# A change to a kernel

A Trainium2 kernel in raw Bass. Each change is traced through the code before it is run; then its result is given, and at the end why.

## The kernel

This version passes the check below. Parts that the changes do not touch are left out, as marked.

~~~python
import concourse.bass as bass
from concourse import mybir
from contextlib import ExitStack
F32 = mybir.dt.float32
F32R = mybir.dt.float32r
ALU = mybir.AluOpType
ACT = mybir.ActivationFunctionType
AX = mybir.AxisListType
P = 128
KIB = 1024
def gnn_lstm_kernel(nc, x, adj, W1, b1, g1, be1, W2, b2, g2, be2,
                    Wg0, bg0, Wg1, bg1, Wih, Whh, bih, bhh, out):
    B, N, D = x.shape
    TT = N // P
    HH = W1.shape[0] // P
    GB = 4
    NG = B // GB
    GC = GB * N
    BANK = 512
    CHUNKS = NG // 2
    CB = 2 * GB
    SKIP = Wih.shape[0]
    GATES = Wih.shape[1] // P
    RG = TT * GB
    EPS = 1e-5
    R_B1, R_G1, R_BE1 = 0, HH, 2 * HH
    R_B2, R_G2, R_BE2 = 3 * HH, 3 * HH + 1, 3 * HH + 2
    R_BIH = 3 * HH + 3
    R_BHH = R_BIH + SKIP * GATES
    ROWS = R_BHH + SKIP * GATES
    ctx = ExitStack()
    with ctx:
# ... lines 33 to 38 left out
        def at(name, shape, dt, offset):
            return nc.alloc_sbuf_tensor_at(name, shape, dt, offset=base + offset)
        NMAT = 2 * SKIP - 1
        HALF = NG // 2
        AT_X, AT_Z, AT_Z2, AT_WL, AT_Y, AT_S, AT_R, AT_SMALL = (
            k * KIB for k in (0, 32, 96, 128, 156, 164, 180, 196))
        x_row = at("x_row", [P, TT, B, D], F32, AT_X)
# ... lines 46 to 48 left out
        z2 = at("z2", [P, NG, GC], F32, AT_Z2)
        agg_hi = at("agg_hi", [P, 2, GC], F32R, AT_Z2)
        agg_lo = at("agg_lo", [P, 2, GC], F32R, AT_Z2 + 8 * KIB)
        ones = at("ones", [P, P], F32, AT_Z2 + 16 * KIB)
# ... lines 53 to 59 stand in the diff
        mid_hi = at("mid_hi", [P, HALF, BANK], F32R, AT_Z2)
        mid_lo = at("mid_lo", [P, HALF, BANK], F32R, AT_Z2 + 8 * KIB)
        cell = at("cell", [P, HALF, BANK], F32, AT_Z2 + 16 * KIB)
        o_row = at("o_row", [P, 2, TT, GB, D], F32, AT_Z2 + 24 * KIB)
        wl_hi = at("wl_hi", [P, NMAT, GATES, P], F32R, AT_WL)
        wl_lo = at("wl_lo", [P, NMAT, GATES, P], F32R, AT_WL + NMAT * 2 * KIB)
        normed = at("normed", [P, 2, TT, GB, D], F32, AT_Y)
        y_col = at("y_col", [P, 2, GC], F32, AT_Y)
        s_hi = at("s_hi", [P, 2, GC], F32R, AT_S)
        s_lo = at("s_lo", [P, 2, GC], F32R, AT_S + 8 * KIB)
# ... lines 70 to 85 stand in the diff
            t = at(name, shape, dt, small["at"])
            small["at"] += -(-row_bytes(shape) // 32) * 32
            return t
        ident = sb("ident", [P, P])
        ident_r = sb("ident_r", [P, P], F32R)
        adj_hi = sb("adj_hi", [P, TT, N], F32R)
        adj_lo = sb("adj_lo", [P, TT, N], F32R)
# ... lines 93 to 96 left out
        vec = sb("vec", [P, ROWS])
        lbias = sb("lbias", [P, SKIP * GATES])
        mv = sb("mv", [P, 3, 2])
        sc_a = sb("sc_a", [P, 3])
# ... lines 101 to 109 stand in the diff
        def both(first):
            return ps[:, first:first + 2, :].rearrange("p a c -> p (a c)")
        def sem(name):
            return ctx.enter_context(nc.semaphore(name))
        ld_adj, ld_w1, ld_w, ld_vec, ld_bg, ld_lstm = (sem(n) for n in ("ld_adj", "ld_w1", "ld_w", "ld_vec", "ld_bg", "ld_lstm"))
        ld_x = [sem(f"ld_x{c}") for c in range(CHUNKS)]
        x_landed = sem("x_landed")
        const_ready = sem("const_ready")
        setup_ps = sem("setup_ps")
        setup_sb = sem("setup_sb")
        rs_ps = sem("rs_ps")
        rs_read = sem("rs_read")
        ident_ready = sem("ident_ready")
        wl_ps, wl_head, wl_done = sem("wl_ps"), sem("wl_head"), sem("wl_done")
        step = sem("step")
# ... lines 125 to 131 stand in the diff
        y_ready, y_ps, x1_ready = sem("y_ready"), sem("y_ps"), sem("x1_ready")
        n_ready, n_head, n_tail = sem("n_ready"), sem("n_head"), sem("n_tail")
        agg2_ps, agg2_head, agg2_tail = (sem(n) for n in ("agg2_ps", "agg2_head", "agg2_tail"))
        r_ps, r_head, r_tail = sem("r_ps"), sem("r_head"), sem("r_tail")
        u_ps, u_head, u_tail = sem("u_ps"), sem("u_head"), sem("u_tail")
        h_ps, h_head, h_tail = sem("h_ps"), sem("h_head"), sem("h_tail")
        gates_ps = sem("gates_ps")
        ig_ready, f_ready, o_ready = sem("ig_ready"), sem("f_ready"), sem("o_ready")
        c_ready, tc_ready, h_done = sem("c_ready"), sem("tc_ready"), sem("h_done")
        out_ps, row_ready = sem("out_ps"), sem("row_ready")
        out_done = [sem(f"out_done{k}") for k in range(2)]
        STEPS = []
        for w in range(1, SKIP + 1):
            count = N // w
            parts = -(-count * GB // BANK)
            for s in range(w):
# ... lines 148 to 153 stand in the diff
            lo = first * w + s
            return v[:, lo:lo + (count - 1) * w + 1:w, :]
        block = ctx.enter_context(nc.Block())
        @block.sync
        def _(sp):
            def load_x(c):
                for t in range(TT):
                    sp.dma_start(x_row[:, t, c * CB:(c + 1) * CB, :],
                                 x[c * CB:(c + 1) * CB, t * P:(t + 1) * P, :].rearrange("b p d -> p b d")
                                 ).then_inc(ld_x[c], 16)
# ... lines 164 to 181 stand in the diff
                sp.dma_start(raw_l[:, SKIP + w - 1, :, :], Whh[w].rearrange("(q p) d -> p q d", p=P)).then_inc(ld_lstm, 16)
            sp.wait_ge(const_ready, 5)
# ... lines 184 to 192 stand in the diff
                for k in range(2):
                    sp.wait_ge(row_ready, 2 * i + k + 1)
                    for t in range(TT):
                        sp.dma_start(out[bass.ds(i * CB + k * GB, GB), t * P:(t + 1) * P, :].rearrange("b p d -> p b d"),
                                     o_row[:, k, t, :, :]).then_inc(out_done[k], 16)
            for k in range(2):
                sp.wait_ge(out_done[k], 16 * TT * (CHUNKS + 1))
        @block.gpsimd
        def _(pool):
# ... lines 202 to 205 left out
            pool.memset(raw_bg[:, :, :], 0.0).then_inc(const_ready, 1)
            pool.memset(ones[:, :], 1.0).then_inc(const_ready, 1)
            pool.memset(rs_rows[:, :].bitcast(F32), 0.0).then_inc(const_ready, 1)
            pool.memset(powers[:, :], -0.5).then_inc(const_ready, 1)
            pool.wait_ge(const_ready, 6)
            links = {"value": 0, "count": 0}
            def link(instruction):
                links["value"] = links["value"] + 1
                links["count"] += 1
                instruction.then_inc(pstep, 1)
                pool.wait_ge(pstep, links["value"])
            def root(n, dst, v):
# ... lines 218 to 257 stand in the diff
                for n in range(TT):
                    last = pe.transpose(ps[:, 0, m * N + n * P:m * N + (n + 1) * P],
                                        raw_a[:, n, m * P:(m + 1) * P], ident[:, :])
# ... lines 261 to 265 left out
            pe.wait_ge(setup_sb, 2)
            for m in range(TT):
                for n in range(TT):
                    last = pe.transpose(ps[:, 4, m * N + n * P:m * N + (n + 1) * P],
                                        a_norm[:, n, m * P:(m + 1) * P], ident[:, :])
            last.then_inc(setup_ps, 1)
# ... lines 272 to 284 stand in the diff
                        pe.wait_ge(z1_sb, 2 * (2 * i + k) + hh + 1)
                        for c in range(2):
                            cols = slice(c * BANK, (c + 1) * BANK)
# ... lines 288 to 290 left out
            pe.wait_ge(ld_vec, 16 * 8)
            pe.wait_ge(z1_sb, 2 + 2 * NG)
            pe.transpose(ps[:, 5, 0:ROWS], raw_v[:, :], ident[0:ROWS, 0:ROWS]).then_inc(setup_ps, 1)
# ... lines 294 to 321 left out
            def rows_again(k):
# ... lines 323 to 326 left out
                last.then_inc(y_ps, 1)
            for k in range(2):
                pe.wait_ge(y_ready, k + 1)
# ... lines 330 to 345 stand in the diff
                for k in range(2):
                    pe.wait_ge(agg2_tail, 2 * i + k + 1)
                    for c in range(2):
                        dst = ps[:, 2 * k + c, :]
# ... lines 350 to 352 left out
                        cols = slice(c * BANK, (c + 1) * BANK)
# ... lines 354 to 368 left out
                for k in range(2):
# ... lines 370 to 374 left out
                    for b in range(GB):
                        for m in range(TT):
                            cols = slice(b * N + m * P, b * N + (m + 1) * P)
                            last = three(ps[:, 4 + 2 * k + b // 2, (b % 2) * N:(b % 2 + 1) * N],
                                         s_hi[:, k, cols], s_lo[:, k, cols],
                                         adj_hi[:, m, :], adj_lo[:, m, :], False, m == TT - 1)
                    last.then_inc(h_ps, 1)
# ... lines 382 to 406 stand in the diff
                for t in range(TT):
                    for b in range(GB):
                        for part, v in enumerate(h_views):
# ... lines 410 to 470 stand in the diff
            def lstm_head(n, bank):
                act.wait_ge(wl_ps, n + 1)
                act.activation(wl_hi[:, n, :, :].rearrange("p q c -> p (q c)"), bank, ACT.Copy).then_inc(wl_head, 1)
# ... lines 474 to 481 left out
            for n in range(4, NMAT):
                lstm_head(n, ps[:, n % 4, :])
            act.wait_ge(bn2_ready, 1)
# ... lines 485 to 498 stand in the diff
                    act.activation(s_hi[:, k, :], both(2 * k), ACT.Copy).then_inc(agg2_head, 1)
                for k in range(2):
                    act.wait_ge(r_ps, 2 * i + k + 1)
                    act.activation(r_hi[:, k, :], both(2 * k), ACT.Relu).then_inc(r_head, 1)
                for k in range(2):
# ... lines 504 to 523 stand in the diff
            def tanh_c(u, q, cols):
                act.wait_ge(c_ready, u + 1)
# ... lines 526 to 557 stand in the diff
                instruction.then_inc(step, 1)
                dve.wait_ge(step, links["value"])
# ... lines 560 to 565 stand in the diff
                        last = dve.bn_stats(lnst[:, k, t * GB + b, :], x_row[:, t, i * CB + (k * GB + b), :])
                last.then_inc(st_ready, 1)
            def batchnorm_affine(n, stats, first, width, rows, done):
# ... lines 569 to 573 left out
                scale, shift_ = sc_a[:, first:first + width], sh_a[:, first:first + width]
                dve.tensor_scalar(v, var, EPS, None, ALU.add).then_inc(var_ready, 1)
# ... lines 576 to 596 left out
            dve.tensor_copy(adj_t[:, :, :].rearrange("p t n -> p (t n)"), ps[:, 0, :]).then_inc(setup_sb, 1)
            dve.wait_ge(setup_sb, 1)
            link(dve.reduce_sum(col, adj_t[:, :, :], axis=AX.X))
            link(dve.scalar_tensor_tensor(out=total, in0=row, scalar=1.0, in1=col, op0=ALU.add, op1=ALU.add))
            dve.tensor_tensor(total, total, diag, ALU.subtract).then_inc(var_ready, 1)
# ... lines 602 to 604 left out
                last = dve.tensor_tensor(a_norm[:, t, block_], a_norm[:, t, block_], ident[:, :], ALU.add)
            link(last)
            dve.wait_ge(root_ready, 1)
# ... lines 608 to 632 stand in the diff
                            dve.bn_stats(st1[:, hh, 2 * (2 * i + k) + c, :],
                                         z1[:, hh, 2 * i + k, c * BANK:(c + 1) * BANK]).then_inc(step, 1)
            with dve.Fori(0, CHUNKS - 1) as i:
# ... lines 636 to 638 left out
            dve.wait_ge(step, links["value"])
            batchnorm_affine(1, [st1[:, hh, :, :] for hh in range(HH)], 0, HH, (R_B1, R_G1, R_BE1), bn1_ready)
            dve.wait_ge(setup_ps, 5)
            dve.tensor_copy(w2_t[:, :, :], ps[:, 6, 0:HH * P].rearrange("p (k c) -> p k c", k=HH)).then_inc(setup_sb, 1)
            dve.wait_ge(rs_ps, 1)
            split(rs_r[:, :], rs_l[:, :], ps[:, 7, 0:N]).then_inc(rs_read, 1)
# ... lines 645 to 661 left out
            with dve.Fori(0, CHUNKS) as i:
                for k in range(2):
# ... lines 664 to 666 left out
                    for c in range(2):
                        dve.bn_stats(st2[:, 2 * (2 * i + k) + c, :],
                                     z2[:, 2 * i + k, c * BANK:(c + 1) * BANK]).then_inc(step, 1)
# ... lines 670 to 672 left out
            dve.wait_ge(step, links["value"])
            batchnorm_affine(2, [st2[:, :, :]], HH, 1, (R_B2, R_G2, R_BE2), bn2_ready)
            for n in range(4, NMAT):
                lstm_tail(n, ps[:, n % 4, :])
            def add_rows(i, k):
                dve.wait_ge(y_ps, 2 * i + k + 1)
# ... lines 679 to 710 stand in the diff
                                             in0=both(4 + 2 * k).rearrange("p (b t) -> p t b", b=GB), scalar=0.0,
                                             in1=head.bitcast(F32), op0=ALU.max, op1=ALU.subtract).then_inc(h_tail, 1)
            for k in range(2):
                add_rows(0, k)
# ... lines 715 to 721 stand in the diff
            PER_HALF = sum((3 if s else 2) for _, s, _, _ in STEPS) * HALF
            start = links["value"]
            with dve.Fori(0, 2) as half:
                links["value"] = half * PER_HALF + start
                def count(instruction):
                    links["value"] = links["value"] + 1
                    instruction.then_inc(step, 1)
                    return links["value"]
                def h_product(u, q, n):
                    _, _, _, windows = STEPS[n]
                    o_, tc_ = (gate[:, q, f, 0:windows * GB] for f in (3, 2))
                    dve.wait_ge(tc_ready, u + 1)
                    return count(dve.tensor_tensor(o_, o_, tc_, ALU.mult))
                def h_parts(q, n):
                    w, s, first, windows = STEPS[n]
                    h_ = gate[:, q, 3, 0:windows * GB]
                    if s < w - 1:
# ... lines 739 to 782 stand in the diff
                    for t, bank in enumerate(((0, 1), (2, 3), (1, 5), (1, 5))[q]):
# ... lines 784 to 789 stand in the diff
def kernel(**inputs):
    import numpy as _np
    import concourse.bacc as _bacc
# ... lines 793 to 800 left out
    shape = arrays["in_x_dram"].shape
# ... lines 802 to 805 left out
~~~

## The check

Each version is built for the chip and then run in the instruction-level simulator with its race detector on. The run must end, and the outputs must be finite and agree with the reference within bounds. A version can fail by a data race, a semaphore race, a deadlock, NaN or inf, wrong values, a read of memory that it has not written, or a refusal by the build. The simulator fills memory that was never written with NaN and refuses most reads of bytes that still belong to an earlier tile.

## Change 1, to the kernel above

~~~diff
--- before.py
+++ after.py
@@ -53,7 +53,13 @@
         rs_r = at("rs_r", [P, N], F32R, AT_Z2 + 17 * KIB)
         rs_l = at("rs_l", [P, N], F32R, AT_Z2 + 18 * KIB)
         bg_l = at("bg_l", [P, 2, P], F32R, AT_Z2 + 19 * KIB)
-        ahat_t = at("ahat_t", [P, TT, N], F32, AT_Z2 + 20 * KIB)
+        ahat_hi = at("ahat_hi", [P, TT, N], F32R, AT_Z2 + 20 * KIB)
+        ahat_lo = at("ahat_lo", [P, TT, N], F32R, AT_Z2 + 26 * KIB)
+        raw_2 = at("raw_2", [P, HH * P], F32, AT_Z2 + 28 * KIB)
+        raw_g = at("raw_g", [P, 2, D], F32, AT_Z2 + 29 * KIB)
+        raw_bg = at("raw_bg", [P, 2, D], F32, AT_Z2 + 30 * KIB)
+        raw_v = at("raw_v", [ROWS, D], F32, AT_Z2 + 31 * KIB)
+        normed2 = at("normed2", [P, 2, TT, GB, D], F32, AT_Z2)
         w1_hi = at("w1_hi", [P, HH, P], F32R, AT_Z2 + 22 * KIB)
         w1_lo = at("w1_lo", [P, HH, P], F32R, AT_Z2 + 23 * KIB)
         adj_t = at("adj_t", [P, TT, N], F32, AT_Z2 + 24 * KIB)
@@ -70,16 +76,15 @@
         r_hi = at("r_hi", [P, 2, GC], F32R, AT_R)
         r_lo = at("r_lo", [P, 2, GC], F32R, AT_R + 8 * KIB)
         gate = at("gate", [P, HALF, GATES, BANK], F32, AT_Y)
-        st1 = at("st1", [P, HH, 2 * NG, 6], F32, AT_S)
-        st2 = at("st2", [P, 2 * NG, 6], F32, AT_S + KIB)
-        w2_t = at("w2_t", [P, HH, P], F32, AT_S + 2 * KIB)
-        raw_a = at("raw_a", [P, TT, N], F32, AT_S + 3 * KIB)
-        a_norm = at("a_norm", [P, TT, N], F32, AT_S + 5 * KIB)
-        raw_1 = at("raw_1", [P, HH, D], F32, AT_S + 7 * KIB)
-        raw_2 = at("raw_2", [P, HH * P], F32, AT_S + 8 * KIB)
-        raw_g = at("raw_g", [P, 2, D], F32, AT_S + 9 * KIB)
-        raw_bg = at("raw_bg", [P, 2, D], F32, AT_S + 10 * KIB)
-        raw_v = at("raw_v", [ROWS, D], F32, AT_S + 11 * KIB)
+        st1 = at("st1", [P, HH, 2 * NG, 6], F32, AT_R + 15 * KIB)
+        st2 = at("st2", [P, 2 * NG, 6], F32, AT_Y)
+        w2_t = at("w2_t", [P, HH, P], F32, AT_R + 14 * KIB)
+        raw_a = at("raw_a", [P, TT, N], F32, AT_Z + 48 * KIB)
+        a_norm = at("a_norm", [P, TT, N], F32, AT_Z + 50 * KIB)
+        raw_1 = at("raw_1", [P, HH, D], F32, AT_Z + 52 * KIB)
+        ahat_t = at("ahat_t", [P, TT, N], F32, AT_Z + 54 * KIB)
+        lnst1 = at("lnst1", [P, CHUNKS, 2 * RG, 6], F32, AT_Z + 60 * KIB)
+        lnt1 = at("lnt1", [P, CHUNKS, 6, 2 * RG], F32, AT_Z + 62 * KIB)
         raw_l = at("raw_l", [P, NMAT, GATES, D], F32, AT_R)
         small = {"at": AT_SMALL}
         def sb(name, shape, dt=F32):
@@ -101,9 +106,11 @@
         sh_a = sb("sh_a", [P, 3])
         deg = sb("deg", [P, 5, TT])
         bnt = sb("bnt", [P, 4, HH])
-        powers = sb("powers", [P, RG])
+        powers = sb("powers", [P, 2 * RG])
         lnst = sb("lnst", [P, 2, RG, 6])
         lnt = sb("lnt", [P, 2, 6, RG])
+        rstd1 = sb("rstd1", [P, CHUNKS, 2 * RG])
+        shift1 = sb("shift1", [P, CHUNKS, 2 * RG])
         rstd = sb("rstd", [P, 2, RG])
         shift = sb("shift", [P, 2, RG])
         ps = ctx.enter_context(nc.psum_tensor("ps", [P, 8, BANK], F32))
@@ -125,7 +132,7 @@
         pstep = sem("pstep")
         var_ready, root_ready = sem("var_ready"), sem("root_ready")
         st_ready, stat_ready = sem("st_ready"), sem("stat_ready")
-        normed_ready, agg_ps, agg_head, agg_tail = (sem(n) for n in ("normed_ready", "agg_ps", "agg_head", "agg_tail"))
+        agg_ps, agg_head, agg_tail = (sem(n) for n in ("agg_ps", "agg_head", "agg_tail"))
         z1_ps, z1_sb = sem("z1_ps"), sem("z1_sb")
         bn1_ready, bn2_ready = sem("bn1_ready"), sem("bn2_ready")
         hid_ready, z2_ps, z2_sb = sem("hid_ready"), sem("z2_ps"), sem("z2_sb")
@@ -148,6 +155,12 @@
                 for c in range(parts):
                     STEPS.append((w, s, c * (count // parts), count // parts))
         UNITS = len(STEPS) * HALF
+        ORDER = [(q, r - q // 2) for r in range(len(STEPS) + 1) for q in range(HALF) if 0 <= r - q // 2 < len(STEPS)]
+        def done_before(half, p):
+            q, n = ORDER[p]
+            if n:
+                return half * UNITS + (UNITS + ORDER.index((q, n - 1)) + 1)
+            return half * UNITS + (ORDER.index((q, len(STEPS) - 1)) + 1)
         CARRIED = sum(s > 0 for _, s, _, _ in STEPS) * HALF
         def seq(t, g, w, s, first, count):
             v = t[:, g, :].rearrange("p (t b) -> p t b", b=GB)
@@ -164,18 +177,14 @@
             sp.dma_start(raw_a[:, :, :], adj.rearrange("(t p) m -> p t m", p=P)).then_inc(ld_adj, 16)
             load_x(0)
             sp.dma_start(raw_1[:, :, :], W1.rearrange("(k p) d -> p k d", p=P)).then_inc(ld_w1, 16)
-            load_x(1)
-            for row, v in ((R_B1, b1), (R_G1, g1), (R_BE1, be1)):
-                sp.dma_start(raw_v[row:row + HH, :], v.rearrange("(k p) -> k p", p=P)).then_inc(ld_vec, 16)
-            for row, v in ((R_B2, b2), (R_G2, g2), (R_BE2, be2)):
-                sp.dma_start(raw_v[row:row + 1, :], v.rearrange("(k p) -> k p", p=P)).then_inc(ld_vec, 16)
-            for row, v in ((R_BIH, bih), (R_BHH, bhh)):
-                sp.dma_start(raw_v[row:row + SKIP * GATES, :], v.rearrange("w (q p) -> (w q) p", p=P)).then_inc(ld_vec, 16)
+            for c in range(1, CHUNKS):
+                load_x(c)
+            for c in range(CHUNKS):
+                sp.wait_ge(ld_x[c], 16 * TT)
+                sp.sem_inc(x_landed, 1)
             sp.dma_start(raw_2[:, :], W2).then_inc(ld_w, 16)
             sp.dma_start(raw_g[:, 0, :], Wg0).then_inc(ld_w, 16)
             sp.dma_start(raw_g[:, 1, :], Wg1).then_inc(ld_w, 16)
-            for c in range(2, CHUNKS):
-                load_x(c)
             for w in range(SKIP):
                 sp.dma_start(raw_l[:, w, :, :], Wih[w].rearrange("(q p) d -> p q d", p=P)).then_inc(ld_lstm, 16)
             for w in range(1, SKIP):
@@ -184,9 +193,6 @@
             for q in (0, 32, 64):
                 for layer, v in ((0, bg0), (1, bg1)):
                     sp.dma_start(raw_bg[q:q + 1, layer, :], v.rearrange("(k p) -> k p", p=P)).then_inc(ld_bg, 16)
-            for c in range(CHUNKS):
-                sp.wait_ge(ld_x[c], 16 * TT)
-                sp.sem_inc(x_landed, 1)
             for k in range(2):
                 sp.sem_inc(out_done[k], 16 * TT)
             with sp.Fori(0, CHUNKS) as i:
@@ -218,40 +224,46 @@
                 pool.wait_ge(var_ready, n + 1)
                 pool.tensor_tensor(dst, v, powers[:, 0:v.shape[-1]], ALU.pow).then_inc(root_ready, 1)
             LN_LINKS = 4
-            def layernorm_stats(n, k):
-                even, odd = lnst[:, k, :, 1], lnst[:, k, :, 4]
-                mean2, diff, both_, sq, v4, less_mean2 = (lnt[:, k, t, :] for t in range(6))
+            def layernorm_stats(n, stats, temps, rstd_, shift_):
+                even, odd = stats[:, :, 1], stats[:, :, 4]
+                mean2, diff, both_, sq, v4, less_mean2 = temps
                 half_r = both_
                 pool.wait_ge(st_ready, n + 1)
                 pool.tensor_tensor(mean2, even, odd, ALU.add)
                 pool.tensor_tensor(diff, even, odd, ALU.subtract)
-                link(pool.tensor_tensor(both_, lnst[:, k, :, 2], lnst[:, k, :, 5], ALU.add))
+                link(pool.tensor_tensor(both_, stats[:, :, 2], stats[:, :, 5], ALU.add))
                 pool.tensor_tensor(sq, diff, diff, ALU.mult)
                 pool.tensor_scalar(less_mean2, mean2, -1.0, None, ALU.mult)
                 link(pool.tensor_scalar(v4, both_, 4.0 / D, 4.0 * EPS, ALU.mult, ALU.add))
                 link(pool.tensor_tensor(v4, v4, sq, ALU.add))
-                link(pool.tensor_tensor(half_r, v4, powers[:, :], ALU.pow))
-                pool.tensor_tensor(shift[:, k, :], less_mean2, half_r, ALU.mult)
-                pool.tensor_scalar(rstd[:, k, :], half_r, 2.0, None, ALU.mult).then_inc(stat_ready, 1)
-            def layernorm_groups(first):
-                start = links["value"]
-                with pool.Fori(0, CHUNKS) as i:
-                    for k in range(2):
-                        links["value"], links["count"] = i * (2 * LN_LINKS) + (start + k * LN_LINKS), 0
-                        layernorm_stats(2 * i + (first + k), k)
-                        assert links["count"] == LN_LINKS
-                links["value"] = start + NG * LN_LINKS
+                link(pool.tensor_tensor(half_r, v4, powers[:, 0:v4.shape[-1]], ALU.pow))
+                pool.tensor_tensor(shift_, less_mean2, half_r, ALU.mult)
+                pool.tensor_scalar(rstd_, half_r, 2.0, None, ALU.mult).then_inc(stat_ready, 1)
             root(0, deg[:, 4, :], deg[:, 3, :])
-            layernorm_groups(0)
+            for c in range(CHUNKS):
+                layernorm_stats(c, lnst1[:, c, :, :], [lnt1[:, c, t, :] for t in range(6)], rstd1[:, c, :], shift1[:, c, :])
             root(1, bnt[:, 1, 0:HH], bnt[:, 0, 0:HH])
             root(2, bnt[:, 1, 0:1], bnt[:, 0, 0:1])
-            layernorm_groups(NG)
+            start = links["value"]
+            with pool.Fori(0, CHUNKS) as i:
+                for k in range(2):
+                    links["value"], links["count"] = i * (2 * LN_LINKS) + (start + k * LN_LINKS), 0
+                    layernorm_stats(2 * i + (CHUNKS + k), lnst[:, k, :, :], [lnt[:, k, t, :] for t in range(6)],
+                                    rstd[:, k, :], shift[:, k, :])
+                    assert links["count"] == LN_LINKS
         @block.tensor
         def _(pe):
             def three(dst, w_hi, w_lo, m_hi, m_lo, start, stop):
                 pe.matmul(dst, w_hi, m_hi, start=start, stop=False, skip_group_check=True)
                 pe.matmul(dst, w_hi, m_lo, start=False, stop=False, skip_group_check=True)
                 return pe.matmul(dst, w_lo, m_hi, start=False, stop=stop, skip_group_check=True)
+            def aggregate(k, a_hi, a_lo, done):
+                for b in range(GB):
+                    for m in range(TT):
+                        rows = slice((m * GB + b) * D, (m * GB + b + 1) * D)
+                        last = three(ps[:, 2 * k + b // 2, (b % 2) * N:(b % 2 + 1) * N], s_hi[:, k, rows], s_lo[:, k, rows],
+                                     a_hi[:, m, :], a_lo[:, m, :], m == 0 and b % 2 == 0, m == TT - 1)
+                last.then_inc(done, 1)
             pe.wait_ge(const_ready, 5)
             pe.wait_ge(ld_adj, 16)
             for m in range(TT):
@@ -272,13 +284,9 @@
             pe.wait_ge(setup_sb, 3)
             with pe.Fori(0, CHUNKS) as i:
                 for k in range(2):
-                    pe.wait_ge(normed_ready, 2 * i + k + 1)
+                    pe.wait_ge(n_tail, 2 * i + k + 1)
                     pe.wait_ge(agg_tail, 2 * i + k + 1)
-                    for b in range(GB):
-                        for m in range(TT):
-                            last = pe.matmul(ps[:, 2 * k + b // 2, (b % 2) * N:(b % 2 + 1) * N],
-                                             normed[:, k, m, b, :], ahat_t[:, m, :], start=m == 0, stop=m == TT - 1)
-                    last.then_inc(agg_ps, 1)
+                    aggregate(k, ahat_hi, ahat_lo, agg_ps)
                 for k in range(2):
                     pe.wait_ge(agg_tail, 2 + 2 * i + k + 1)
                     for hh in range(HH):
@@ -330,16 +338,9 @@
                 rows_again(k)
             def graph_layers(i, more):
                 for k in range(2):
-                    pe.wait_ge(n_tail, 2 * i + k + 1)
-                    for b in range(GB):
-                        for m in range(TT):
-                            last = three(ps[:, 2 * k + b // 2, (b % 2) * N:(b % 2 + 1) * N],
-                                         s_hi[:, k, (m * GB + b) * D:(m * GB + b + 1) * D],
-                                         s_lo[:, k, (m * GB + b) * D:(m * GB + b + 1) * D],
-                                         adj_hi[:, m, :], adj_lo[:, m, :], m == 0 and b % 2 == 0, m == TT - 1)
-                    last.then_inc(agg2_ps, 1)
-                if more:
-                    for k in range(2):
+                    pe.wait_ge(n_tail, NG + 2 * i + k + 1)
+                    aggregate(k, adj_hi, adj_lo, agg2_ps)
+                    if more:
                         pe.wait_ge(y_ready, 2 * i + 2 + k + 1)
                         pe.wait_ge(h_tail, 2 * i + k + 1)
                         rows_again(k)
@@ -382,25 +383,24 @@
             with pe.Fori(0, CHUNKS - 1) as i:
                 graph_layers(i, True)
             graph_layers(CHUNKS - 1, False)
-            def unit(half, n, j, k):
+            def unit(half, p):
+                q, n = ORDER[p]
                 w, s, first, count = STEPS[n]
-                cols = count * GB
-                u = 2 * j + (half * UNITS + n * HALF + k)
-                g = 2 * j + (half * HALF + k)
+                cols, k, g = count * GB, q % 2, half * HALF + q
                 x_hi, x_lo = (seq(t, g, w, s, first, count) for t in (h_hi, h_lo))
-                order = (0, 2, 1, 3) if s else (0, 2, 3)
-                pe.wait_ge(o_ready, u + 1)
+                gates = (0, 2, 1, 3) if s else (0, 2, 3)
+                pe.wait_ge(o_ready, half * UNITS + p + 1)
                 if s == 0 and w > 1:
-                    pe.wait_ge(h_done, u + 1)
-                for q in order:
-                    last = three(ps[:, 4 * k + q, 0:cols], wl_hi[:, w - 1, q, :], wl_lo[:, w - 1, q, :],
+                    pe.wait_ge(h_done, done_before(half, p))
+                for f in gates:
+                    last = three(ps[:, 4 * k + f, 0:cols], wl_hi[:, w - 1, f, :], wl_lo[:, w - 1, f, :],
                                  x_hi, x_lo, True, s == 0)
                 if s:
-                    pe.wait_ge(h_done, u + 1)
-                    m_hi, m_lo = mid_hi[:, 2 * j + k, 0:cols], mid_lo[:, 2 * j + k, 0:cols]
-                    for q in order:
-                        last = three(ps[:, 4 * k + q, 0:cols], wl_hi[:, SKIP + w - 2, q, :],
-                                     wl_lo[:, SKIP + w - 2, q, :], m_hi, m_lo, False, True)
+                    pe.wait_ge(h_done, done_before(half, p))
+                    m_hi, m_lo = mid_hi[:, q, 0:cols], mid_lo[:, q, 0:cols]
+                    for f in gates:
+                        last = three(ps[:, 4 * k + f, 0:cols], wl_hi[:, SKIP + w - 2, f, :],
+                                     wl_lo[:, SKIP + w - 2, f, :], m_hi, m_lo, False, True)
                 last.then_inc(gates_ps, 1)
             def rows_out(g, banks_):
                 h_views = [t[:, g, :].rearrange("p (t b) -> p b t", b=GB) for t in (h_hi, h_lo)]
@@ -410,61 +410,70 @@
                             last = pe.matmul(ps[:, banks_[t], b * D:(b + 1) * D], v[:, b, t * P:(t + 1) * P],
                                              ident_r[:, :], start=part == 0, stop=part == 1, skip_group_check=True)
                 last.then_inc(out_ps, 1)
+            def finished(half, q):
+                return (half + 1) * UNITS + ORDER.index((q, len(STEPS) - 1)) + 1
+            pe.wait_ge(h_tail, 2 + NG)
             for half in range(2):
-                for n in range(len(STEPS)):
-                    if n == 0:
-                        for q in range(HALF):
-                            if half == 0:
-                                pe.wait_ge(h_tail, 2 + (NG if q else 1))
-                            else:
-                                pe.wait_ge(row_ready, 2)
-                                pe.wait_ge(o_ready, 2 + UNITS)
-                            unit(half, 0, q // 2, q % 2)
-                            if half and q < 2:
-                                pe.wait_ge(h_done, 4 + UNITS - 2 + q + 1)
-                                pe.wait_ge(row_ready, 2 + q)
-                                rows_out(2 + q, (1, 5))
-                        continue
-                    if half == 1 and n == 3:
-                        pe.wait_ge(row_ready, HALF)
-                    with pe.Fori(0, 2) as j:
-                        for k in range(2):
-                            unit(half, n, j, k)
-                done = (half + 1) * UNITS
-                pe.wait_ge(o_ready, 2 + done - 1)
-                for q in range(2):
-                    pe.wait_ge(h_done, 4 + done - HALF + q + 1)
-                    rows_out(half * HALF + q, (2 * q, 2 * q + 1))
-            pe.wait_ge(o_ready, 2 + done)
+                for p, (q, n) in enumerate(ORDER):
+                    if half and p < 2:
+                        pe.wait_ge(row_ready, 2)
+                    if n == len(STEPS) - 1 and q == 2:
+                        for first_q in range(2):
+                            pe.wait_ge(h_done, finished(half, first_q))
+                            pe.wait_ge(o_ready, half * UNITS + p + 1)
+                            rows_out(half * HALF + first_q, (2 * first_q, 2 * first_q + 1))
+                        pe.wait_ge(row_ready, half * HALF + 2)
+                    unit(half, p)
+                    if half and p in (1, 3):
+                        last_q = 2 + p // 2
+                        pe.wait_ge(h_done, finished(0, last_q))
+                        pe.wait_ge(o_ready, UNITS + 2)
+                        pe.wait_ge(row_ready, last_q)
+                        rows_out(last_q, (1, 5))
+                        if p == 3:
+                            pe.wait_ge(row_ready, HALF)
             for q in range(2, HALF):
-                pe.wait_ge(h_done, 4 + done - HALF + q + 1)
+                pe.wait_ge(h_done, finished(1, q))
+                pe.wait_ge(o_ready, 2 + 2 * UNITS)
                 pe.wait_ge(row_ready, HALF + q)
                 rows_out(HALF + q, (1, 5))
         @block.scalar
         def _(act):
             act.sem_inc(z1_sb, 2)
             act.sem_inc(o_ready, 2)
-            def normalise(i, k, n, *done):
-                act.wait_ge(stat_ready, n)
+            for row, v in ((R_B1, b1), (R_G1, g1), (R_BE1, be1)):
+                act.dma_start(raw_v[row:row + HH, :], v.rearrange("(k p) -> k p", p=P)).then_inc(ld_vec, 16)
+            for row, v in ((R_B2, b2), (R_G2, g2), (R_BE2, be2)):
+                act.dma_start(raw_v[row:row + 1, :], v.rearrange("(k p) -> k p", p=P)).then_inc(ld_vec, 16)
+            for row, v in ((R_BIH, bih), (R_BHH, bhh)):
+                act.dma_start(raw_v[row:row + SKIP * GATES, :], v.rearrange("w (q p) -> (w q) p", p=P)).then_inc(ld_vec, 16)
+            def normalise(dst, i, k, rstd_, shift_, first):
                 for t in range(TT):
                     for b in range(GB):
-                        m = t * GB + b
-                        last = act.activation(normed[:, k, t, b, :], x_row[:, t, i * CB + (k * GB + b), :], ACT.Relu,
-                                              bias=shift[:, k, m:m + 1], scale=rstd[:, k, m:m + 1])
-                for s in done:
-                    last.then_inc(s, 1)
+                        m = first + t * GB + b
+                        last = act.activation(dst[:, k, t, b, :], x_row[:, t, i * CB + (k * GB + b), :], ACT.Relu,
+                                              bias=shift_[:, m:m + 1], scale=rstd_[:, m:m + 1])
+                last.then_inc(n_ready, 1)
+            def rows_head(src, n, k):
+                act.wait_ge(n_ready, n + 1)
+                act.activation(s_hi[:, k, :], src[:, k, :, :, :].rearrange("p t b d -> p (t b d)"),
+                               ACT.Copy).then_inc(n_head, 1)
             for k in range(2):
-                normalise(0, k, k + 1, normed_ready)
+                act.wait_ge(stat_ready, 1)
+                normalise(normed, 0, k, rstd1[:, 0, :], shift1[:, 0, :], k * RG)
+                rows_head(normed, k, k)
             def first_half(i, more):
                 for k in range(2):
                     act.wait_ge(agg_ps, 2 * i + k + 1)
                     act.activation(agg_hi[:, k, :], both(2 * k), ACT.Copy).then_inc(agg_head, 1)
                 for k in range(2):
+                    if more:
+                        act.wait_ge(stat_ready, i + 2)
+                        normalise(normed, i + 1, k, rstd1[:, i + 1, :], shift1[:, i + 1, :], k * RG)
+                        rows_head(normed, 2 * i + 2 + k, k)
                     for hh in range(HH):
                         act.wait_ge(z1_ps, 2 * (2 * i + k) + hh + 1)
                         act.activation(z1[:, hh, 2 * i + k, :], both(4 + 2 * hh), ACT.Copy).then_inc(z1_sb, 1)
-                    if more:
-                        normalise(i + 1, k, 2 * i + 2 + k + 1, normed_ready)
             with act.Fori(0, CHUNKS - 1) as i:
                 first_half(i, True)
             first_half(CHUNKS - 1, False)
@@ -485,14 +494,10 @@
             def batchnormed(i, k):
                 act.activation(y_col[:, k, :], z2[:, 2 * i + k, :], ACT.Identity,
                                bias=sh_a[:, 2:3], scale=sc_a[:, 2:3]).then_inc(y_ready, 1)
-            def rows_head(i, k):
-                act.wait_ge(n_ready, 2 * i + k + 1)
-                act.activation(s_hi[:, k, :], normed[:, k, :, :, :].rearrange("p t b d -> p (t b d)"),
-                               ACT.Copy).then_inc(n_head, 1)
             def graph_layers(i, more):
                 if more:
                     for k in range(2):
-                        act.wait_ge(n_tail, 2 * i + k + 1)
+                        act.wait_ge(y_ps, 2 * i + k + 1)
                         batchnormed(i + 1, k)
                 for k in range(2):
                     act.wait_ge(agg2_ps, 2 * i + k + 1)
@@ -504,20 +509,23 @@
                     act.wait_ge(u_ps, 2 * i + k + 1)
                     act.activation(s_hi[:, k, :], both(4 + 2 * k), ACT.Copy).then_inc(u_head, 1)
                 if more:
-                    normalise(i + 1, 0, NG + 2 * i + 2 + 1, n_ready)
+                    act.wait_ge(stat_ready, CHUNKS + 2 * i + 2 + 1)
+                    normalise(normed2, i + 1, 0, rstd[:, 0, :], shift[:, 0, :], 0)
                 for k in range(2):
                     act.wait_ge(h_ps, 2 * i + k + 1)
                     if more:
-                        rows_head(i + 1, k)
+                        rows_head(normed2, NG + 2 * i + 2 + k, k)
                     act.activation(h_hi[:, 2 * i + k, :].rearrange("p (t b) -> p t b", b=GB),
                                    both(4 + 2 * k).rearrange("p (b t) -> p t b", b=GB), ACT.Relu).then_inc(h_head, 1)
                     if more and k == 0:
-                        normalise(i + 1, 1, NG + 2 * i + 2 + 2, n_ready)
+                        act.wait_ge(stat_ready, CHUNKS + 2 * i + 2 + 2)
+                        normalise(normed2, i + 1, 1, rstd[:, 1, :], shift[:, 1, :], 0)
             for k in range(2):
                 batchnormed(0, k)
             for k in range(2):
-                normalise(0, k, NG + k + 1, n_ready)
-                rows_head(0, k)
+                act.wait_ge(stat_ready, CHUNKS + k + 1)
+                normalise(normed2, 0, k, rstd[:, k, :], shift[:, k, :], 0)
+                rows_head(normed2, NG + k, k)
             with act.Fori(0, CHUNKS - 1) as i:
                 graph_layers(i, True)
             graph_layers(CHUNKS - 1, False)
@@ -526,32 +534,30 @@
                 act.activation(gate[:, q, 2, 0:cols], cell[:, q, 0:cols], ACT.Tanh).then_inc(tc_ready, 1)
             with act.Fori(0, 2) as half:
                 before = None
-                carried = 0
-                for n, (w, s, first, count) in enumerate(STEPS):
+                for p, (q, n) in enumerate(ORDER):
+                    w, s, first, count = STEPS[n]
                     cols = count * GB
-                    for q in range(HALF):
-                        k = q % 2
-                        u = half * UNITS + (n * HALF + q)
-                        def function(f, func):
-                            col = (w - 1) * GATES + f
-                            return act.activation(gate[:, q, f, 0:cols], ps[:, 4 * k + f, 0:cols], func,
-                                                  bias=lbias[:, col:col + 1])
-                        act.wait_ge(gates_ps, u + 1)
-                        act.wait_ge(h_done, u + 1)
-                        function(0, ACT.Sigmoid)
-                        function(2, ACT.Tanh).then_inc(ig_ready, 1)
-                        if s:
-                            function(1, ACT.Sigmoid).then_inc(f_ready, 1)
-                        function(3, ACT.Sigmoid).then_inc(o_ready, 1)
-                        if before:
-                            tanh_c(*before)
-                        before = (u, q, cols)
+                    u = half * UNITS + p
+                    def function(f, func):
+                        col = (w - 1) * GATES + f
+                        return act.activation(gate[:, q, f, 0:cols], ps[:, 4 * (q % 2) + f, 0:cols], func,
+                                              bias=lbias[:, col:col + 1])
+                    act.wait_ge(gates_ps, u + 1)
+                    act.wait_ge(h_done, done_before(half, p))
+                    function(0, ACT.Sigmoid)
+                    function(2, ACT.Tanh).then_inc(ig_ready, 1)
+                    if s:
+                        function(1, ACT.Sigmoid).then_inc(f_ready, 1)
+                    function(3, ACT.Sigmoid).then_inc(o_ready, 1)
+                    if before:
+                        tanh_c(*before)
+                    before = (u, q, cols)
                 tanh_c(*before)
         @block.vector
         def _(dve):
             for s in (agg_tail, z2_sb, h_tail):
                 dve.sem_inc(s, 2)
-            dve.sem_inc(h_done, HALF)
+            dve.sem_inc(h_done, UNITS)
             links = {"value": 0}
             def link(instruction):
                 links["value"] = links["value"] + 1
@@ -560,6 +566,10 @@
             def split(head, tail, src):
                 link(dve.tensor_copy(head, src))
                 return dve.tensor_tensor(tail, src, head.bitcast(F32), ALU.subtract)
+            def rows_tail(src, n, k):
+                dve.wait_ge(n_head, n + 1)
+                dve.tensor_tensor(s_lo[:, k, :], src[:, k, :, :, :].rearrange("p t b d -> p (t b d)"),
+                                  s_hi[:, k, :].bitcast(F32), ALU.subtract).then_inc(n_tail, 1)
             def row_stats(i, k):
                 for t in range(TT):
                     for b in range(GB):
@@ -608,25 +618,33 @@
             for t in range(TT):
                 last = dve.tensor_scalar(a_norm[:, t, :], a_norm[:, t, :], dinv[:, t:t + 1], None, ALU.mult)
             last.then_inc(setup_sb, 1)
-            dve.wait_ge(x_landed, 1)
-            for k in range(2):
-                row_stats(0, k)
+            def chunk_stats(c):
+                dve.wait_ge(x_landed, c + 1)
+                for k in range(2):
+                    for t in range(TT):
+                        for b in range(GB):
+                            last = dve.bn_stats(lnst1[:, c, (k * TT + t) * GB + b, :], x_row[:, t, c * CB + k * GB + b, :])
+                last.then_inc(st_ready, 1)
+            chunk_stats(0)
             dve.wait_ge(setup_ps, 2)
             split(w1_hi[:, :, :], w1_lo[:, :, :], ps[:, 1, 0:HH * P].rearrange("p (k c) -> p k c", k=HH))
             dve.wait_ge(setup_ps, 3)
             for m in range(TT):
                 last = dve.tensor_scalar(ahat_t[:, m, :], ps[:, 4, m * N:(m + 1) * N], dinv[:, m:m + 1], None, ALU.mult)
-            last.then_inc(setup_sb, 1)
+            link(last)
+            split(ahat_hi[:, :, :], ahat_lo[:, :, :], ahat_t[:, :, :]).then_inc(setup_sb, 1)
+            for k in range(2):
+                rows_tail(normed, k, k)
+            for c in range(1, CHUNKS):
+                chunk_stats(c)
             def first_half(i, more):
-                if more:
-                    dve.wait_ge(x_landed, i + 2)
                 for k in range(2):
                     dve.wait_ge(agg_head, 2 * i + k + 1)
                     dve.tensor_tensor(agg_lo[:, k, :], both(2 * k), agg_hi[:, k, :].bitcast(F32),
                                       ALU.subtract).then_inc(agg_tail, 1)
                 for k in range(2):
                     if more:
-                        row_stats(i + 1, k)
+                        rows_tail(normed, 2 * i + 2 + k, k)
                     for hh in range(HH):
                         dve.wait_ge(z1_sb, 2 + 2 * (2 * i + k) + hh + 1)
                         for c in range(2):
@@ -679,32 +697,33 @@
                 g4 = x_row[:, :, bass.ds(i * CB + k * GB, GB), :]
                 dve.tensor_tensor(g4, ps[:, 4 + 2 * k:6 + 2 * k, :].rearrange("p t (b d) -> p t b d", b=GB), g4,
                                   ALU.add).then_inc(x1_ready, 1)
-            def rows_tail(i, k):
-                dve.wait_ge(n_head, 2 * i + k + 1)
-                dve.tensor_tensor(s_lo[:, k, :], normed[:, k, :, :, :].rearrange("p t b d -> p (t b d)"),
-                                  s_hi[:, k, :].bitcast(F32), ALU.subtract).then_inc(n_tail, 1)
             def graph_layers(i, more):
                 for k in range(2):
+                    if more and k:
+                        dve.wait_ge(x1_ready, 2 * i + 2 + k)
                     dve.wait_ge(agg2_head, 2 * i + k + 1)
                     dve.tensor_tensor(s_lo[:, k, :], both(2 * k), s_hi[:, k, :].bitcast(F32),
                                       ALU.subtract).then_inc(agg2_tail, 1)
-                for k in range(2):
+                    if more and k:
+                        row_stats(i + 1, 0)
                     if more:
                         add_rows(i + 1, k)
-                        dve.wait_ge(x1_ready, 2 * i + 2 + k + 1)
+                if more:
+                    dve.wait_ge(x1_ready, 2 * i + 4)
+                for k in range(2):
                     dve.wait_ge(r_head, 2 * i + k + 1)
                     dve.scalar_tensor_tensor(out=r_lo[:, k, :], in0=both(2 * k), scalar=0.0,
                                              in1=r_hi[:, k, :].bitcast(F32), op0=ALU.max,
                                              op1=ALU.subtract).then_inc(r_tail, 1)
-                    if more:
-                        row_stats(i + 1, k)
+                if more:
+                    row_stats(i + 1, 1)
                 for k in range(2):
                     dve.wait_ge(u_head, 2 * i + k + 1)
                     dve.tensor_tensor(s_lo[:, k, :], both(4 + 2 * k), s_hi[:, k, :].bitcast(F32),
                                       ALU.subtract).then_inc(u_tail, 1)
                 for k in range(2):
                     if more:
-                        rows_tail(i + 1, k)
+                        rows_tail(normed2, NG + 2 * i + 2 + k, k)
                     dve.wait_ge(h_head, 2 * i + k + 1)
                     head = h_hi[:, 2 * i + k, :].rearrange("p (t b) -> p t b", b=GB)
                     dve.scalar_tensor_tensor(out=h_lo[:, 2 * i + k, :].rearrange("p (t b) -> p t b", b=GB),
@@ -715,7 +734,7 @@
                 dve.wait_ge(x1_ready, k + 1)
                 row_stats(0, k)
             for k in range(2):
-                rows_tail(0, k)
+                rows_tail(normed2, NG + k, k)
             with dve.Fori(0, CHUNKS - 1) as i:
                 graph_layers(i, True)
             graph_layers(CHUNKS - 1, False)
@@ -739,44 +758,7 @@
                         return mid_hi[:, q, 0:windows * GB], mid_lo[:, q, 0:windows * GB], h_
                     hi, lo = (seq(t, half * HALF + q, w, s, first, windows) for t in (h_hi, h_lo))
                     return hi, lo, h_.rearrange("p (t b) -> p t b", b=GB)
-                before = None
-                forgets = 0
-                for n, (w, s, first, windows) in enumerate(STEPS):
-                    cols = windows * GB
-                    for q in range(HALF):
-                        u = half * UNITS + (n * HALF + q)
-                        i_, f_, g_ = (gate[:, q, f, 0:cols] for f in range(3))
-                        c_ = cell[:, q, 0:cols]
-                        if before:
-                            h_there = h_product(*before)
-                            hi, lo, h_ = h_parts(before[1], before[2])
-                        dve.wait_ge(ig_ready, u + 1)
-                        if s == 0:
-                            dve.tensor_tensor(c_, i_, g_, ALU.mult).then_inc(c_ready, 1)
-                        else:
-                            dve.tensor_tensor(i_, i_, g_, ALU.mult)
-                        if before:
-                            dve.wait_ge(step, h_there)
-                            head_there = count(dve.tensor_copy(hi, h_))
-                        if s:
-                            dve.wait_ge(f_ready, half * CARRIED + (forgets + 1))
-                            forgets += 1
-                            kept_there = count(dve.tensor_tensor(f_, f_, c_, ALU.mult))
-                        if before:
-                            dve.wait_ge(step, head_there)
-                            dve.tensor_tensor(lo, h_, hi.bitcast(F32), ALU.subtract).then_inc(h_done, 1)
-                        if s:
-                            dve.wait_ge(step, kept_there)
-                            dve.tensor_tensor(c_, i_, f_, ALU.add).then_inc(c_ready, 1)
-                        before = (u, q, n)
-                for q in range(HALF):
-                    if q == 2:
-                        h_there = h_product(*before)
-                        hi, lo, h_ = h_parts(before[1], before[2])
-                        dve.wait_ge(step, h_there)
-                        head_there = count(dve.tensor_copy(hi, h_))
-                        dve.wait_ge(step, head_there)
-                        dve.tensor_tensor(lo, h_, hi.bitcast(F32), ALU.subtract).then_inc(h_done, 1)
+                def add_result(q):
                     g = half * HALF + q
                     dve.wait_ge(out_ps, g + 1)
                     dve.wait_ge(out_done[q % 2], half * (2 * 16 * TT) + (q // 2 + 1) * 16 * TT)
@@ -784,6 +766,47 @@
                         last = dve.tensor_tensor(o_row[:, q % 2, t, :, :], ps[:, bank, :].rearrange("p (b d) -> p b d", b=GB),
                                                  x_row[:, t, bass.ds(g * GB, GB), :], ALU.add)
                     last.then_inc(row_ready, 1)
+                before = None
+                forgets = 0
+                for p, (q, n) in enumerate(ORDER):
+                    w, s, first, windows = STEPS[n]
+                    cols = windows * GB
+                    u = half * UNITS + p
+                    i_, f_, g_ = (gate[:, q, f, 0:cols] for f in range(3))
+                    c_ = cell[:, q, 0:cols]
+                    if before:
+                        h_there = h_product(*before)
+                        hi, lo, h_ = h_parts(before[1], before[2])
+                    dve.wait_ge(ig_ready, u + 1)
+                    if s == 0:
+                        dve.tensor_tensor(c_, i_, g_, ALU.mult).then_inc(c_ready, 1)
+                    else:
+                        dve.tensor_tensor(i_, i_, g_, ALU.mult)
+                    if before:
+                        dve.wait_ge(step, h_there)
+                        head_there = count(dve.tensor_copy(hi, h_))
+                    if s:
+                        dve.wait_ge(f_ready, half * CARRIED + (forgets + 1))
+                        forgets += 1
+                        kept_there = count(dve.tensor_tensor(f_, f_, c_, ALU.mult))
+                    if before:
+                        dve.wait_ge(step, head_there)
+                        dve.tensor_tensor(lo, h_, hi.bitcast(F32), ALU.subtract).then_inc(h_done, 1)
+                    if s:
+                        dve.wait_ge(step, kept_there)
+                        dve.tensor_tensor(c_, i_, f_, ALU.add).then_inc(c_ready, 1)
+                    before = (u, q, n)
+                    if n == len(STEPS) - 1 and q == 2:
+                        for first_q in range(2):
+                            add_result(first_q)
+                h_there = h_product(*before)
+                hi, lo, h_ = h_parts(before[1], before[2])
+                dve.wait_ge(step, h_there)
+                head_there = count(dve.tensor_copy(hi, h_))
+                dve.wait_ge(step, head_there)
+                dve.tensor_tensor(lo, h_, hi.bitcast(F32), ALU.subtract).then_inc(h_done, 1)
+                for last_q in range(2, HALF):
+                    add_result(last_q)
 _INS = ['x', 'adj', 'L0_gnn_W1', 'L0_gnn_b1', 'L0_gnn_g1', 'L0_gnn_be1', 'L0_gnn_W2', 'L0_gnn_b2', 'L0_gnn_g2',
         'L0_gnn_be2', 'L1_gnn_Wg0', 'L1_gnn_bg0', 'L1_gnn_Wg1', 'L1_gnn_bg1', 'L1_gnn_Wih', 'L1_gnn_Whh',
         'L1_gnn_bih', 'L1_gnn_bhh']
~~~

### Trace

1. The diff, hunk by hunk.
- Layout: `ahat_hi`, `ahat_lo`, `raw_2`, `raw_g`, `raw_bg`, `raw_v`, `normed2` go into the `AT_Z2` area. `st1` and `w2_t` go to `AT_R`, `st2` to `AT_Y`. `raw_a`, `a_norm`, `raw_1`, `ahat_t`, `lnst1`, `lnt1` go into the upper `AT_Z`.
- Small area: `powers` doubles; `rstd1`, `shift1` are new.
- Semaphores: `normed_ready` removed. New helpers `ORDER` and `done_before`; `h_done` now starts at `UNITS`.
- sync: all x chunks load first; the vector loads move to the scalar queue.
- gpsimd: four whole-chunk statistics, then the per-group loop.
- tensor: one `aggregate` for both layers; graph-layer order; LSTM units in `ORDER`; output transposes placed between units.
- scalar, vector: split normalised rows, `normed2`, LSTM in `ORDER`, `add_result` placed inside the unit loop.

2. Sizes. `x_row` fills 32 KiB, `both` covers two banks, and `mid_lo` starts 8 KiB after `mid_hi` at 2 KiB per q. These fit TT=2, N=256, D=128, B=32, NG=8, CHUNKS=4, HALF=4. `AT_WL` holds 28 KiB, which gives NMAT=7 and SKIP=4.

3. Layout overlaps. Taking `z1` to fill the 64 KiB from `AT_Z` (its declaration is left out), offset 48 KiB is hh=1, group 4, first written at i=2. `raw_a`, `a_norm`, `raw_1` and `ahat_t` are last read, in the printed lines, before `setup_sb` reaches 3, and tensor waits for that before any z1 product. `lnst1` and `lnt1` lie in group 7, written at i=3; scalar has passed `stat_ready` 4 at i=2, after gpsimd's last read. `st1` (768 bytes at `AT_R`+15 KiB) and `w2_t` (+14 KiB) clear `raw_l`, which ends at +14 KiB. `normed2` covers z2 groups 0 and 1. `batchnormed(0, k)` reads those first, and `stat_ready` CHUNKS+k+1 follows through `y_ready`, `y_ps` and `st_ready`. The readers of `raw_2` and `raw_bg` are in left-out lines. The printed lines show no clash.

4. Small area: growth is 32+256+256 = 544 bytes. Four declarations there are left out, so the total cannot be formed.

5. First layer. Does `s_hi[:, k]` get overwritten while tensor reads it? `first_half` waits `agg_ps` 2i+k+1 for both k before `rows_head(normed, 2*i+2+k, k)`, and `rows_tail` follows `n_head`. `n_tail` runs to 8 here, then the second layer waits NG+2i+k+1. `start=m == 0 and b % 2 == 0` clears the bank once; b=1 finds its columns clear and overwrites, the first idiom that the Trainium skill gives on its page "PSUM — Partial Sum Buffer". Closed. `bias=shift_[:, m:m+1]` now has a register-held offset inside the loop; the Trainium skill does not say whether a pointer scalar may be so addressed.

6. gpsimd counts. Four unrolled calls of 4 links give 16; the loop starts at 16 with 8 per trip. `st_ready` gets 4 chunk increments, then the loop waits CHUNKS+2i+k+1. `powers[:, 0:16]` exists. Closed.

7. Second layer. `add_rows(i+1, 0)` raises `x1_ready` to 2i+3, the value awaited before `row_stats(i+1, 0)`; 2i+4 is awaited before `r_tail`. `rows_again(k)` needs `y_ready` 2i+3+k, for which scalar needs `y_ps` 2i+k+1 from the previous trip. At i=0 these are 1 and 2, from the initial pair. No cycle.

8. LSTM order. `STEPS` has 2+2+3+4 = 11 entries, so UNITS=44. `ORDER` begins (0,0),(1,0),(0,1),(1,1),(2,0),(3,0). It ends with p=38 (0,10), 39 (1,10), 40 (2,9), 41 (3,9), 42 (2,10), 43 (3,10). Parity of q alternates, so `o_ready` p+1 (start 2) frees the bank set used by p−2. `done_before` for p=2 is 44+0+1 = 45, raised by vector while it handles p=1, after scalar's p=1. For p=42 it is 44+40+1 = 85, raised while vector handles p=41. The chain runs as far as this.

9. Can tensor's new wait before p=42 be met? At half 0, p=42 it satisfies `if n == len(STEPS) - 1 and q == 2`. It waits `h_done` 83 and then 84 (p=38 and 39, raised by vector at p=39 and 40), and `o_ready` 43 (units 0..40 evacuated). All are reachable. It runs `rows_out(0, (0, 1))` and `rows_out(1, (2, 3))`, then `pe.wait_ge(row_ready, half * HALF + 2)`, that is 2, and only after that `unit(half, p)`.

10. Who raises `row_ready`? In the printed lines, only `last.then_inc(row_ready, 1)` in `add_result`. Sync waits `row_ready` at 2i+k+1 from 1 upwards before storing `o_row`, so the count starts at 0. Vector calls `add_result(0)` and `add_result(1)` at the end of its own loop body, under the same condition, hence at p=42 and after that whole body.

11. Must the body of p=42 wait for unit 42? It opens with `h_product(*before)` for unit 41: `dve.wait_ge(tc_ready, u + 1)`, value 42. Scalar issues `tanh_c` of unit 41 only inside its p=42 iteration, after `act.wait_ge(gates_ps, u + 1)` (value 43) and four activations. `gates_ps` 43 comes from the last matmul of tensor's unit 42. Next in vector's body stands `dve.wait_ge(ig_ready, u + 1)` at 43, also from scalar's p=42.

12. The cycle: tensor holds unit 42 until `row_ready` 2; vector raises `row_ready` only after its p=42 body; that body needs `tc_ready` 42 and `ig_ready` 43 from scalar; scalar needs `gates_ps` 43 from tensor's unit 42. Could another order break it? Each wait blocks its own in-order stream, and `add_result` has no earlier call: the only other one is after the loop, for q=2 and 3. The old code had no such wait: all units were issued, then `rows_out`, then `add_result`. The loop closes on every schedule, in half 0.

13. Remaining places. In half 1, `rows_out(2, (1, 5))` after p=1 waits `finished(0, 2)` = 44+42+1 = 87 and `row_ready` 2, which would agree with vector's tail of half 0, `add_result(2)` and `add_result(3)`. The run does not get there.

14. Weighing. The layout and both graph layers close, apart from left-out declarations and the register-held bias. The four-wait cycle at half 0, p=42 is certain and independent of timing. The forecast is a hang: tensor on `row_ready`, scalar on `gates_ps`, vector on `tc_ready`.

Verdict before the run: it deadlocks (chance of passing: 3 in 100).

### Result

The version deadlocked.

~~~text
DeadlockException: Deadlock detected!
simulate(): machine quiescent with 6 timeline(s) still parked — deadlock:
  Core 0: DVE waits for ACT, ACT waits for PE, PE waits for DVE.
  The program has branches, so an instruction said to be still to come may never run.
  Core 0: DVE is stuck at I-5612 (TensorTensor, kernel.py:753): tc_ready (Sem159) is 41 and must be >= 42. ACT I-3532 (Activation, kernel.py:534) adds 1 on each pass of its loop, and ACT is stuck in that loop at I-3993; 43 more instructions would add to it.
  Core 0: ACT is stuck at I-3993 (RegisterAlu, just before kernel.py:543): gates_ps (Sem154) is 42 and must be >= 43. PE I-1846 (Matmult, kernel.py:259) would add 1, but comes 24 instructions after I-1821, where PE is stuck; 45 more instructions would add to it.
  Core 0: PE is stuck at I-1821 (EventSemaphore, just before kernel.py:257): row_ready (Sem162) is 0 and must be >= 2. DVE I-5648 (TensorTensor, kernel.py:766) would add 1, but comes 15 instructions after I-5612, where DVE is stuck; 3 more instructions would add to it.
  Core 0: PL is stuck at I-5777 (EventSemaphore): barrier_Pool_Activation_PE_DVE_SP_gather (Sem96) is 0 and must be >= 4. SP I-5774 (Drain) would add 1, but comes 13 instructions after I-5780, where SP is stuck; 3 more instructions would add to it.
  Core 0: SP is stuck at I-5780 (FusedRegOps, just before kernel.py:202): row_ready (Sem162) is 0 and must be >= 1. DVE I-5648 (TensorTensor, kernel.py:766) would add 1, but comes 15 instructions after I-5612, where DVE is stuck; 3 more instructions would add to it.
~~~

## Trying a fix

Steps 9 to 12 found it: `row_ready` 0 of 2 holds PE, `gates_ps` 42 of 43 holds ACT, `tc_ready` 41 of 42 holds DVE. Both `add_result` calls must precede the p=42 `h_product`; dropping PE's wait would let unit 42 overwrite unread banks 0 to 3.

~~~diff
--- before.py
+++ after.py
@@ -770,4 +770,7 @@
                 forgets = 0
                 for p, (q, n) in enumerate(ORDER):
+                    if n == len(STEPS) - 1 and q == 2:
+                        for first_q in range(2):
+                            add_result(first_q)
                     w, s, first, windows = STEPS[n]
                     cols = windows * GB
@@ -797,7 +800,4 @@
                         dve.tensor_tensor(c_, i_, f_, ALU.add).then_inc(c_ready, 1)
                     before = (u, q, n)
-                    if n == len(STEPS) - 1 and q == 2:
-                        for first_q in range(2):
-                            add_result(first_q)
                 h_there = h_product(*before)
                 hi, lo, h_ = h_parts(before[1], before[2])
~~~

At the top of p=42 vector has already raised `h_done` to 85, and `out_ps` 2 needs only `h_done` 84 and `o_ready` 43. So `row_ready` reaches 2 before unit 42 is needed; half 1 repeats this at 6. The `step` count is unchanged. The half boundary also closes by count: `rows_out(3, (1, 5))` needs `o_ready` 48 and `h_done` 88, both reachable. A hidden race in the new layouts or a wrong value remains the risk. Chance of passing: 85 in 100.

The patched version passed the check.

The pass confirms that the cycle is gone and that the run ends with outputs within bounds in both halves; the patched version was not run on a chip. The patch cures the fault and keeps tensor's `row_ready` wait and the output transposes between units. It adds no wait: tensor's `row_ready` wait already puts unit 42 behind both `add_result` calls. The move is one change in two hunks, and no other printed place shows the same slip.

## Why change 1 failed

The rule comes from the code: an engine's stream blocks at its own wait, so an increment placed behind a wait that needs the held unit cannot release it. The Trainium skill says on its page "Trainium Architecture — The Big Picture" that engines have their own instruction streams and synchronise only through semaphores, so a chip should hang too; it was not run there. Before the change, half 0 issued all its units without a `row_ready` wait.

The trace in hindsight. Steps 9 to 12 decided it. Step 1 says that all x chunks load first, but the load of `raw_a` stands before them and that of `raw_1` between chunks 0 and 1. Step 3 claims more than the print shows for `raw_1`: no printed line of an engine reads it. For `ahat_t` the step holds, since the split that reads it carries vector's third printed increment of `setup_sb`. Step 12's account of the old code holds for half 0 only: in half 1 that code waited on `row_ready` before units and issued `rows_out(2 + q, (1, 5))` among them. Step 2 infers input shapes that are not printed, and steps 3 and 4 rest on left-out declarations. The patched version keeps the layouts and the register-held bias of step 5, so those doubts are settled for the check. It also gets past the half 1 waits of step 13, which the failing run did not reach.

To carry over. When a change puts a wait into an engine's stream, check that the awaited increment stands, in its own engine's stream, ahead of every wait that needs the work being held back, directly or through another engine; in a software-pipelined loop the end of an iteration is too late if its start has such a wait.
